# A change to a kernel

A Trainium2 kernel in Tile for eight cores. Each change is traced through the code before it is run; then its result is given, and at the end why.

## The inputs

From the reference program:

~~~python
kernel_name = 'mk_prb_d1_jaxref_r8_7be27f'
_drawn_inputs = setup_float32
def setup_float32(seed: int=0):
    np.random.seed(seed)
    _w = jnp.asarray
    def _L0_attn_setup():
        import jax, jax.numpy as jnp
        import numpy as np
        N, L, D_IN, H, HD, D_OUT = (4, 256, 128, 16, 64, 128)
        DIM = H * HD
        key = jax.random.key(0)
        ks = jax.random.split(key, 5)
        s_in = 1.0 / np.sqrt(D_IN)
        s_d = 1.0 / np.sqrt(DIM)
        return {'data': jax.random.normal(ks[0], (N, L, D_IN), jnp.float32), 'W_qkv': jax.random.uniform(ks[1], (D_IN, 3 * DIM), jnp.float32, -s_in, s_in), 'b_qkv': jax.random.uniform(ks[2], (3 * DIM,), jnp.float32, -s_in, s_in), 'W_out': jax.random.uniform(ks[3], (DIM, D_OUT), jnp.float32, -s_d, s_d), 'b_out': jax.random.uniform(ks[4], (D_OUT,), jnp.float32, -s_d, s_d)}
    _L0_attn_in = _L0_attn_setup()
    def _L0_ffn_setup():
        import jax, jax.numpy as jnp
        import numpy as np
        from jax import lax
        T, B, I, M, O = (32, 64, 128, 128, 128)
        def _xavier(key, shape):
            fan_out, fan_in = shape
            limit = float(np.sqrt(6.0 / (fan_in + fan_out)))
            return jax.random.uniform(key, shape, jnp.float32, -limit, limit)
        key = jax.random.key(0)
        ks = jax.random.split(key, 9)
        x = jax.random.normal(ks[0], (T, B, I), jnp.float32)
        return {'x': x, 'wf': _xavier(ks[1], (M, I)), 'uf': _xavier(ks[2], (M, M)), 'bf': jnp.zeros((M,), jnp.float32), 'wi': _xavier(ks[3], (M, I)), 'ui': _xavier(ks[4], (M, M)), 'bi': jnp.zeros((M,), jnp.float32), 'wc': _xavier(ks[5], (M, I)), 'uc': _xavier(ks[6], (M, M)), 'bc': jnp.zeros((M,), jnp.float32), 'wo': _xavier(ks[7], (O, I)), 'uo': _xavier(ks[8], (O, M)), 'bo': jnp.zeros((O,), jnp.float32), 'in_c': jnp.zeros((M,), jnp.float32)}
    _L0_ffn_in = _L0_ffn_setup()
    _d = {'L0_attn_data': _L0_attn_in['data'], 'L0_attn_W_qkv': _L0_attn_in['W_qkv'], 'L0_attn_b_qkv': _L0_attn_in['b_qkv'], 'L0_attn_W_out': _L0_attn_in['W_out'], 'L0_attn_b_out': _L0_attn_in['b_out'], 'L0_ffn_wf': _L0_ffn_in['wf'], 'L0_ffn_uf': _L0_ffn_in['uf'], 'L0_ffn_bf': _L0_ffn_in['bf'], 'L0_ffn_wi': _L0_ffn_in['wi'], 'L0_ffn_ui': _L0_ffn_in['ui'], 'L0_ffn_bi': _L0_ffn_in['bi'], 'L0_ffn_wc': _L0_ffn_in['wc'], 'L0_ffn_uc': _L0_ffn_in['uc'], 'L0_ffn_bc': _L0_ffn_in['bc'], 'L0_ffn_wo': _L0_ffn_in['wo'], 'L0_ffn_uo': _L0_ffn_in['uo'], 'L0_ffn_bo': _L0_ffn_in['bo'], 'L0_ffn_in_c': _L0_ffn_in['in_c']}
    _x0 = _d['L0_attn_data']
    _d['L0_attn_data'] = jax.random.normal(jax.random.fold_in(jax.random.key(0), 1), (8, 512, 128), dtype=_x0.dtype)
    del _x0
    return _d
def setup_float32(seed=0):
    import zlib
    import numpy as np
    out = dict(_drawn_inputs(seed))
    spreads = {'L0_ffn_bf': (0.0, 0.736),
     'L0_ffn_bi': (0.0, 0.698),
     'L0_ffn_bc': (0.0, 0.1),
     'L0_ffn_bo': (0.0, 0.1),
     'L0_ffn_in_c': (0.0, 0.8)}
    factors = {'L0_attn_W_qkv': 3.775, 'L0_attn_b_out': 3.666}
    for name, (base, spread) in spreads.items():
        noise = np.random.default_rng([zlib.crc32(name.encode()), seed]).standard_normal(out[name].shape)
        drawn = base * np.exp(spread * noise) if base else spread * noise
        out[name] = jnp.asarray(drawn.astype(out[name].dtype))
    for name, factor in factors.items():
        out[name] = (out[name] * factor).astype(out[name].dtype)
    return out
def setup_inputs():
    return {k: jnp.asarray(v).astype(jnp.bfloat16) for k, v in setup_float32(0).items()}
~~~

## The kernel

This version passes the check below.

~~~python
from contextlib import ExitStack
import concourse.bass as bass
from concourse import mybir
from concourse.masks import make_identity
from concourse.replica_groups import get_cc_xor_peer_info
AF = mybir.ActivationFunctionType
ALU = mybir.AluOpType
BF = mybir.dt.bfloat16
F32 = mybir.dt.float32
ET = mybir.EngineType
PSUM = bass.MemoryType.PSUM
ALL8 = [list(range(8))]
RL_MIN, RL_MAX = 2.0**-60, 2.0**60
NP = 8
def input_shard_spec():
    return {"L0_attn_data": (("core_a", "core_b", "hbm"), None, None)}
def kernel(tc, ins, outs):
    nc = tc.nc
    full = lambda h: h[tuple(slice(None) for _ in h.shape)]
    ins = {k: full(v) for k, v in ins.items()}
    out = full(outs[0])
    with ExitStack() as es:
        cp = es.enter_context(tc.tile_pool(name="const", bufs=1))
        wp = es.enter_context(tc.tile_pool(name="work", bufs=2))
        ppool = es.enter_context(tc.tile_pool(name="pp", bufs=4))
        ps_s = es.enter_context(tc.tile_pool(name="ps_s", bufs=2, space=PSUM))
        ps_y = es.enter_context(tc.tile_pool(name="ps_y", bufs=1, space=PSUM))
        ps_m = es.enter_context(tc.tile_pool(name="ps_m", bufs=3, space=PSUM))
        xl = cp.tile([128, 8, 64], BF, name="xl")
        call = cp.tile([128, 8, 64], BF, name="call")
        y_all = [cp.tile([128 if j == 0 else 64, 8, 2, 128], BF, name=f"yall{j}") for j in range(3)]
        ok_all = cp.tile([128, 8, 1], F32, name="ok_all")
        y_redo = cp.tile([128, 8, 512], BF, name="y_redo")
        cc = es.enter_context(
            tc.collective(
                replica_groups=ALL8,
                shared_outs=[xl[:], call[:]] + [y[:] for y in y_all] + [ok_all[:], y_redo[:]],
                sems=7,
            )
        )
        es.enter_context(
            tc.manual_schedule(engines={ET.PE, ET.Activation, ET.DVE, ET.Pool, ET.SP})
        )
        x_sb = cp.tile([128, 4, 128], BF, name="x_sb")
        x_hi = cp.tile([128, 2, 128], BF, name="x_hi")
        w_sb = cp.tile([128, 3072], BF, name="w_sb")
        wout = cp.tile([128, NP, 128], BF, name="wout")
        brow = cp.tile([128, 128], BF, name="brow")
        ffw = cp.tile([128, 8, 128], BF, name="ffw")
        bo_b = cp.tile([128, 128], BF, name="bo_b")
        bout_b = cp.tile([128, 128], BF, name="bout_b")
        ident = cp.tile([128, 128], BF, name="ident")
        zz = cp.tile([128, 512], BF, name="zz")
        V = cp.tile([128, 4, 16, 65], BF, name="V")
        eps = cp.tile([128, 1], F32, name="eps")
        W = ins["L0_attn_W_qkv"]
        w3 = w_sb[:].rearrange("p (k c) -> p k c", k=3)
        W3 = W.rearrange("p (k c) -> p k c", k=3)
        gate_names = ["wf", "wc", "wi", "wo", "uf", "uc", "ui", "uo"]
        nc.sync.dma_start(x_sb[:], ins["L0_attn_data"].flatten().rearrange("(p t d) -> p t d", p=128, t=4))
        nc.sync.dma_start(w3[:, :, 0:256], W3[:, :, 0:256])
        nc.scalar.preload_act_table(AF.Sqrt)
        nc.vector.memset(zz[:], 0.0)
        nc.vector.memset(brow[:], 0.0)
        nc.vector.memset(eps[:], 1e-5)
        make_identity(nc, ident[:])
        nc.sync.dma_start(brow[0:24, :], ins["L0_attn_b_qkv"].rearrange("(r c) -> r c", r=24))
        for j, n in enumerate(["in_c", "bf", "bc", "bi"]):
            (nc.sync, nc.scalar)[j // 2].dma_start(brow[24 + j : 25 + j, :], ins["L0_ffn_" + n].rearrange("(r c) -> r c", r=1))
        for j in (0, 1, 2, 4, 5):
            nc.gpsimd.dma_start(ffw[:, j, :], ins["L0_ffn_" + gate_names[j]])
        nc.gpsimd.memset(V[:, :, :, 64:65], 1.0)
        for j in (3, 6, 7):
            nc.sync.dma_start(ffw[:, j, :], ins["L0_ffn_" + gate_names[j]])
        for k in (2, 1, 0):
            nc.sync.dma_start(w3[:, k, 256:1024], W3[:, k, 256:1024])
        xf = ins["L0_attn_data"].flatten().rearrange("(b p f d) -> f p b d", b=2, p=64, f=4)
        for a in range(2):
            nc.sync.dma_start(x_hi[a * 64 : a * 64 + 64], xf[2 + a])
        for dst, n in ((bo_b, "L0_ffn_bo"), (bout_b, "L0_attn_b_out")):
            nc.sync.dma_start(dst[:], ins[n].rearrange("(r c) -> r c", r=1).to_broadcast([128, 128]))
        wq = lambda hp: w_sb[:, hp * 128 : hp * 128 + 128]
        wk = lambda hp: w_sb[:, 1024 + hp * 128 : 1024 + hp * 128 + 128]
        wv = lambda hp: w_sb[:, 2048 + hp * 128 : 2048 + hp * 128 + 128]
        mm = nc.tensor.matmul
        yac = ps_y.tile([128, 4, 128], F32, name="yac")
        def warm(n, cols=512):
            for j in range(n):
                mm(yac[:].rearrange("p a b -> p (a b)")[:, 0:cols], zz[:, 0:128], zz[:, 0:cols],
                   start=True, stop=True, skip_group_check=True)
        stats = cp.tile([128, 4, 6], F32, name="stats")
        mv = cp.tile([128, 4, 2], F32, name="mv")
        rstd = cp.tile([128, 4], F32, name="rstd")
        sd = cp.tile([128, 4], F32, name="sd")
        xn = cp.tile([128, 4, 128], BF, name="xn")
        xnT = cp.tile([128, 512], BF, name="xnT")
        def ln_stats(h):
            for t in (2 * h, 2 * h + 1):
                nc.vector.bn_stats(stats[:, t, :], x_sb[:, t, :])
            for t in (2 * h, 2 * h + 1):
                nc.vector.bn_aggr(mv[:, t, :], stats[:, t, :])
            sl = slice(2 * h, 2 * h + 2)
            nc.scalar.activation(sd[:, sl], mv[:, sl, 1], AF.Sqrt, bias=eps[:])
        def ln_apply(h):
            sl = slice(2 * h, 2 * h + 2)
            nc.vector.reciprocal(rstd[:, sl], sd[:, sl])
            for t in (2 * h, 2 * h + 1):
                nc.vector.tensor_scalar(
                    xn[:, t, :], x_sb[:, t, :], mv[:, t, 0:1], rstd[:, t : t + 1],
                    op0=ALU.subtract, op1=ALU.mult,
                )
        def ln_transpose(h):
            pt = ps_m.tile([128, 2, 128], BF, name="pt", tag="m")
            for j in range(2):
                nc.tensor.transpose(pt[:, j, :], xn[:, 2 * h + j, :], ident[:])
            return pt
        bcol = cp.tile([128, 28], F32, name="bcol")
        KT_all = cp.tile([128, NP, 512], BF, name="kt")
        QT_all = cp.tile([128, NP, 512], BF, name="qt")
        KT = [KT_all[:, hp, :] for hp in range(NP)]
        QT = [QT_all[:, hp, :] for hp in range(NP)]
        def proj_k(hp):
            ps = ps_m.tile([128, 512], F32, name="pk", tag="m")
            mm(ps[:], wk(hp), xnT[:], start=True, stop=True)
            nc.vector.tensor_scalar(KT[hp], ps[:], bcol[:, 8 + hp : 9 + hp], None, op0=ALU.add)
        def proj_q(hp):
            ps = ps_m.tile([128, 512], F32, name="pq", tag="m")
            mm(ps[:], wq(hp), xnT[:], start=True, stop=True)
            nc.vector.tensor_scalar(QT[hp], ps[:], bcol[:, hp : hp + 1], None, op0=ALU.add)
        def proj_v(hp):
            ps = ps_m.tile([128, 4, 128], F32, name="pvv", tag="m")
            for t in range(4):
                mm(ps[:, t, :], xnT[:, t * 128 : (t + 1) * 128], wv(hp), start=t == 0, stop=t == 3, skip_group_check=True)
            nc.vector.tensor_copy(
                V[:, :, 2 * hp : 2 * hp + 2, 0:64], ps[:].rearrange("p t (h d) -> p t h d", h=2)
            )
        ffT = cp.tile([128, 8, 128], BF, name="ffT")
        def lstm_weights(half):
            p = ps_m.tile([128, 4, 128], BF, name="pw", tag="m")
            for j in range(4):
                nc.tensor.transpose(p[:, j, :], ffw[:, half * 4 + j, :], ident[:])
            nc.vector.tensor_scalar(
                ffT[:, half * 4 : half * 4 + 4 : 2, :], p[:, 0:4:2, :], 0.5, None, op0=ALU.mult
            )
            nc.vector.tensor_copy(ffT[:, half * 4 + 1 : half * 4 + 4 : 2, :], p[:, 1:4:2, :])
        st = [cp.tile([128, 4, 64], F32, name=f"st{i}") for i in range(2)]
        cbf = [cp.tile([128, 64], BF, name=f"cbf{i}") for i in range(2)]
        gb = cp.tile([128, 3, 1], F32, name="gb")
        def lstm_init():
            nc.gpsimd.tensor_copy(st[0][:, 0, :], bcol[:, 24:25].to_broadcast([128, 64]))
            nc.gpsimd.tensor_copy(cbf[0][:], bcol[:, 24:25].to_broadcast([128, 64]))
            nc.gpsimd.tensor_copy(gb[:, 1, :], bcol[:, 26:27])
            nc.gpsimd.tensor_scalar(gb[:, 0::2, 0], bcol[:, 25:28:2], 0.5, None, op0=ALU.mult)
        def lstm_gates(n):
            g = ps_m.tile([128, 3, 64], F32, name="g", tag="m")
            for j in range(3):
                mm(g[:, j, :], ffT[:, j, :], xl[:, n, :], start=j == 0, stop=False, skip_group_check=True)
            for j in range(3):
                mm(g[:, j, :], ffT[:, 4 + j, :], cbf[n % 2][:], start=False, stop=j == 2, skip_group_check=True)
            z = wp.tile([128, 3, 64], F32, name="z")
            nc.vector.tensor_tensor(z[:], g[:], gb[:].to_broadcast([128, 3, 64]), op=ALU.add)
            return z
        def lstm_rest(n, z):
            s, s2 = st[n % 2], st[(n + 1) % 2]
            nc.scalar.activation(s[:, 1:4, :], z[:], AF.Tanh)
            nc.gpsimd.tensor_scalar(s[:, 1::2, :], s[:, 1::2, :], 0.5, 0.5, op0=ALU.mult, op1=ALU.add)
            m = wp.tile([128, 2, 64], F32, name="m")
            nc.gpsimd.tensor_tensor(m[:], s[:, 0::2, :], s[:, 1::2, :], op=ALU.mult)
            nc.gpsimd.tensor_tensor(cbf[(n + 1) % 2][:], m[:, 0, :], m[:, 1, :], op=ALU.add)
            if n < 7:
                nc.gpsimd.tensor_tensor(s2[:, 0, :], m[:, 0, :], m[:, 1, :], op=ALU.add)
        hz = cp.tile([128, 4, 128], F32, name="hz")
        xh = cp.tile([128, 4, 128], F32, name="xh")
        def c_exchange():
            inc = cc.remote_dma_broadcast_einops(
                call[:], cbf[0][:], remote_sem=cc.sems[1], repeat="R p f -> S p R f"
            )
            cc.wait_inc(cc.sems[1], inc, acquire=[call[:]])
        def x_bias():
            for h, x in enumerate((x_sb[:, 0:2], x_hi[:])):
                nc.gpsimd.tensor_tensor(
                    xh[:, 2 * h : 2 * h + 2], x, bout_b[:].unsqueeze(1).to_broadcast([128, 2, 128]), op=ALU.add
                )
        def h_out():
            ps = ps_m.tile([128, 4, 128], F32, name="hps", tag="m")
            cf = call[:].rearrange("p r f -> p (r f)")
            for t in range(4):
                cols = slice(t * 128, t * 128 + 128)
                mm(ps[:, t, :], xnT[:, cols], ffT[:, 3, :], start=t == 0, stop=False, skip_group_check=True)
                mm(ps[:, t, :], cf[:, cols], ffT[:, 7, :], start=False, stop=t == 3, skip_group_check=True)
            nc.vector.tensor_tensor(hz[:], ps[:], bo_b[:].unsqueeze(1).to_broadcast([128, 4, 128]), op=ALU.add)
        def h_tanh():
            nc.scalar.activation(hz[:], hz[:], AF.Tanh)
            nc.gpsimd.tensor_tensor(xh[:], xh[:], hz[:], op=ALU.add)
        OT = cp.tile([128, NP, 512], BF, name="OT")
        P = {}
        def s_tiles(u):
            nt = u[2]
            nk = 4 // nt
            return nk, 128 * nt, 4 // nk
        def qk(u, j):
            hp, t0, _ = u
            nk, nq, _ = s_tiles(u)
            s = ps_s.tile([128, 2, nk, nq], F32, name="s", tag="s")
            for k in range(nk):
                kt = j * nk + k
                for hd in range(2):
                    pr = slice(hd * 64, hd * 64 + 64)
                    mm(
                        s[:, hd, k, :], KT[hp][pr, kt * 128 : (kt + 1) * 128],
                        QT[hp][pr, t0 * 128 : t0 * 128 + nq],
                        start=k == 0, stop=k == nk - 1, skip_group_check=True,
                    )
            return s
        def exp(u, j, s):
            nk, nq, _ = s_tiles(u)
            p = ppool.tile([128, 2, nk, nq], BF, name="p")
            nc.scalar.activation(p[:], s[:], AF.Exp, scale=0.125)
            P[u, j] = p
        PV = {}
        def pv(u, kts=range(4), pool=ps_m, tag="m"):
            hp, t0, nt = u
            if 0 in kts:
                PV[u] = pool.tile([128, 2, 2, 65], F32, name="pvps", tag=tag)
            pv_ps = PV[u]
            nk, _, _ = s_tiles(u)
            for kt in kts:
                for qt in range(nt):
                    for hd in range(2):
                        mm(
                            pv_ps[:, qt, hd, :], P[u, kt // nk][:, hd, kt % nk, qt * 128 : (qt + 1) * 128],
                            V[:, kt, hp * 2 + hd, :], start=(kt == 0 and qt == 0 and hd == 0),
                            stop=(kt == 3 and qt == nt - 1 and hd == 1), skip_group_check=True,
                        )
        O = {}
        rl_all = cp.tile([128, 64, 1], F32, name="rl_all")
        rl_used = [0]
        def norm(u):
            nt = u[2]
            pv_ps = PV[u]
            k = rl_used[0]
            rl_used[0] += 2 * nt
            rl = rl_all[:, k : k + 2 * nt, :].rearrange("p (a b) c -> p a b c", b=2)
            nc.vector.reciprocal(rl, pv_ps[:, 0:nt, :, 64:65])
            o = wp.tile([128, 2, 2, 64], BF, name="o")
            nc.vector.tensor_tensor(
                o[:, 0:nt], pv_ps[:, 0:nt, :, 0:64], rl.to_broadcast([128, nt, 2, 64]), op=ALU.mult
            )
            O[u] = o
        def o_transpose(u, act=False):
            o_evac(u, o_turn(u), act)
        def o_turn(u):
            hp, t0, nt = u
            pt = ps_m.tile([128, 2, 128], BF, name="pto", tag="m")
            for qt in range(nt):
                nc.tensor.transpose(pt[:, qt, :], O[u][:, qt].rearrange("p h d -> p (h d)"), ident[:])
            return pt
        def o_evac(u, pt, act=False):
            hp, t0, nt = u
            dst, src = OT[:, hp, t0 * 128 : (t0 + nt) * 128], pt[:, 0:nt].rearrange("p a b -> p (a b)")
            if act:
                nc.scalar.activation(dst, src, AF.Identity, bias=bcol[:, 16 + hp : 17 + hp])
            else:
                nc.vector.tensor_scalar(dst, src, bcol[:, 16 + hp : 17 + hp], None, op0=ALU.add)
        def y_part(u):
            hp, t0, nt = u
            for t in range(t0, t0 + nt):
                mm(
                    yac[:, t, :], OT[:, hp, t * 128 : (t + 1) * 128], wout[:, hp, :],
                    start=hp == 0 and t == 0, stop=hp == NP - 1, skip_group_check=True,
                )
        y_sb = [cp.tile([128, 2 if j == 0 else 1, 128], BF, name=f"y{j}") for j in range(3)]
        def y_copy(j):
            t0, nt = ((0, 2), (2, 1), (3, 1))[j]
            nc.vector.tensor_tensor(y_sb[j][:], yac[:, t0 : t0 + nt, :], xh[:, t0 : t0 + nt], op=ALU.add)
        def send(js):
            for arm in tc.SwitchCoreId([ET.Pool], n=256):
                r = arm.logical % 8
                peer = get_cc_xor_peer_info(arm.logical, r, node_id_4=arm.node_id_4)
                for j in js:
                    dst = y_all[j][:, r]
                    if j == 0:
                        moves = [(dst.rearrange("p a b -> p (a b)"), y_sb[j][:].rearrange("p a b -> p (a b)"))]
                    else:
                        moves = [(dst[:, a, :], y_sb[j][a * 64 : a * 64 + 64, 0, :]) for a in range(2)]
                    for d, src in moves:
                        cc.remote_dma(
                            d, src, remote_sem=cc.sems[2 + j], pid=peer.peer_pid,
                            routing_id=peer.peer_routing_id, dma_engine_mask=peer.peer_dma_mask,
                        )
                    if r == 0:
                        masks = [
                            get_cc_xor_peer_info(arm.logical + q, q, node_id_4=arm.node_id_4).peer_dma_mask
                            for q in range(8)
                        ]
                        cc.wait_inc(
                            cc.sems[2 + j], len(moves) * sum(bin(m).count("1") for m in masks),
                            acquire=[y_all[j][:]],
                        )
        pid = nc.sync.partition_id()
        def store():
            with tc.If(pid == 0):
                nc.sync.dma_start(out.rearrange("r (p f) o -> p r f o", f=4)[:, :, 0:2, :], y_all[0][:])
                for b in range(2):
                    rows = out[:, b * 256 : b * 256 + 256, :].rearrange("r (p f) o -> p r f o", f=4)
                    nc.sync.dma_start(rows[:, :, 2:4, :], y_all[1 + b][:])
        ones = cp.tile([128, 128], F32, name="ones")
        nc.gpsimd.memset(ones[:], 1.0)
        def all_in_range():
            ok = cp.tile([128, 64], F32, name="ok")
            cnt = cp.tile([128, 1], F32, name="cnt")
            total = cp.tile([128, 1], mybir.dt.int32, name="total")
            rl2 = rl_all[:].rearrange("p a b -> p (a b)")
            nc.vector.tensor_scalar(ok[:], rl2, RL_MIN, None, op0=ALU.is_ge)
            nc.vector.scalar_tensor_tensor(
                ok[:], rl2, RL_MAX, ok[:], op0=ALU.is_le, op1=ALU.mult, accum_out=cnt[:]
            )
            inc = cc.remote_dma_broadcast_einops(
                ok_all[:], cnt[:], remote_sem=cc.sems[5], repeat="R p f -> S p R f"
            )
            cc.wait_inc(cc.sems[5], inc, acquire=[ok_all[:]])
            ps = ps_m.tile([128, 8], F32, name="okps", tag="m")
            mm(ps[:], ones[:], ok_all[:].rearrange("p a b -> p (a b)"), start=True, stop=True)
            with nc.allow_low_precision("counts up to 65536 are exact"):
                nc.vector.tensor_reduce(total[:], ps[:], axis=mybir.AxisListType.X, op=ALU.add)
            return nc.values_load(
                total[0:1, 0:1], engines=(ET.PE, ET.Activation, ET.DVE, ET.Pool, ET.SP), min_val=0, max_val=65536
            )
        def redo():
            yb = ps_s.tile([128, 4, 128], F32, name="yb", tag="s")
            mm(yb[:].rearrange("p a b -> p (a b)"), zz[:, 0:128], zz[:], start=True, stop=False, skip_group_check=True)
            with tc.For_i(0, NP) as hp, tc.For_i(0, 4) as t:
                one = lambda ap: ap.rearrange("p a b -> p (a b)")
                o = wp.tile([128, 128], BF, name="o_r")
                q = wp.tile([128, 128], BF, name="q_r")
                k = wp.tile([128, 512], BF, name="k_r")
                nc.scalar.copy(q[:], one(QT_all[:, bass.ds(hp, 1), bass.ds(t * 128, 128)]))
                nc.scalar.copy(k[:], one(KT_all[:, bass.ds(hp, 1), :]))
                for hd in range(2):
                    pr = slice(hd * 64, hd * 64 + 64)
                    sc = ps_m.tile([128, 512], F32, name="sc", tag="m")
                    mm(sc[:], q[pr, :], k[pr, :], start=True, stop=True)
                    mx = wp.tile([128, 1], F32, name="mx")
                    nc.vector.reduce_max(mx[:], sc[:], axis=mybir.AxisListType.X)
                    nc.vector.tensor_scalar(mx[:], mx[:], -0.125, None, op0=ALU.mult)
                    p = wp.tile([128, 4, 128], BF, name="p_r")
                    nc.scalar.activation(one(p[:]), sc[:], AF.Exp, bias=mx[:], scale=0.125)
                    pt = ps_m.tile([128, 4, 128], BF, name="pt_r", tag="m")
                    for kt in range(4):
                        nc.tensor.transpose(pt[:, kt, :], p[:, kt, :], ident[:])
                    pts = wp.tile([128, 4, 128], BF, name="pts")
                    nc.vector.tensor_copy(pts[:], pt[:])
                    ov = ps_m.tile([128, 65], F32, name="ov", tag="m")
                    for kt in range(4):
                        mm(ov[:], pts[:, kt, :], one(V[:, kt, bass.ds(hp * 2 + hd, 1), :]), start=kt == 0, stop=kt == 3)
                    rs = wp.tile([128, 1], F32, name="rs")
                    nc.vector.reciprocal(rs[:], ov[:, 64:65])
                    nc.vector.tensor_scalar(o[:, pr], ov[:, 0:64], rs[:], None, op0=ALU.mult)
                pt = ps_m.tile([128, 128], BF, name="pto_r", tag="m")
                nc.tensor.transpose(pt[:], o[:], ident[:])
                ot = wp.tile([128, 128], BF, name="ot_r")
                nc.vector.tensor_scalar(ot[:], pt[:], bcol[:, bass.ds(hp + 16, 1)], None, op0=ALU.add)
                mm(
                    one(yb[:, bass.ds(t, 1), :]), ot[:], one(wout[:, bass.ds(hp, 1), :]),
                    start=False, stop=False, skip_group_check=True,
                )
            y_r = cp.tile([128, 512], BF, name="y_r")
            y_r4 = y_r[:].rearrange("p (t o) -> p t o", t=4)
            nc.vector.tensor_tensor(y_r4, yb[:], xh[:], op=ALU.add)
            inc = cc.remote_dma_broadcast_einops(
                y_redo[:], y_r[:], remote_sem=cc.sems[6], repeat="R p f -> S p R f"
            )
            cc.wait_inc(cc.sems[6], inc, acquire=[y_redo[:]])
            yr = y_redo[:].rearrange("p r (t o) -> p r t o", t=4)
            with tc.If(pid == 0):
                rows = out.rearrange("r (p f) o -> p r f o", f=4)
                nc.sync.dma_start(rows[:, :, 0:2, :], yr[:, :, 0:2, :])
                for b in range(2):
                    for a in range(2):
                        nc.sync.dma_start(
                            rows[b * 64 : b * 64 + 64, :, 2 + a, :], yr[a * 64 : a * 64 + 64, :, 2 + b, :]
                        )
        U = [(hp, t0, 2) for hp in range(5) for t0 in (0, 2)]
        U += [(5, 0, 2), (6, 0, 2), (7, 0, 2), (5, 2, 2), (6, 2, 2)]
        TAIL = [(7, 2, 1), (7, 3, 1)]
        K, Q, Vp = proj_k, proj_q, proj_v
        PIECES = {
            0: [(Vp, 0)],
            2: [(K, 2), (Vp, 1)],
            3: [(Q, 2)],
            4: [(Vp, 2), (K, 3)],
            5: [(Q, 3)],
            6: [(Vp, 3), (K, 4)],
            7: [(Q, 4), (K, 5)],
            8: [(Vp, 4), (Q, 5)],
            9: [(K, 6), (Q, 6)],
            10: [(K, 7), (Vp, 5)],
            11: [(Q, 7), (Vp, 6)],
            12: [(Vp, 7)],
        }
        FIRST_STEP, H_SLOT = 1, 12
        def half_proj(ps, w, h):
            mm(ps[:, 0:256], w, xnT[:, h * 256 : h * 256 + 256], start=True, stop=True, skip_group_check=True)
            return ps
        warm(8)
        ln_stats(0)
        ln_stats(1)
        nc.scalar.preload_act_table(AF.Exp)
        ptb = ps_s.tile([128, 128], BF, name="ptb", tag="s")
        ln_apply(0)
        ln_apply(1)
        flat = lambda ap: ap.rearrange("p a b -> p (a b)")
        pt0 = ln_transpose(0)
        nc.tensor.transpose(ptb[:], brow[:], ident[:])
        nc.scalar.copy(bcol[:], ptb[:, 0:28])
        nc.vector.tensor_copy(xnT[:, 0:256], flat(pt0[:]))
        pt1 = ln_transpose(1)
        nc.scalar.copy(
            xnT[:, 256:512].rearrange("k (b a p) -> k a b p", b=2, a=2),
            pt1[:].rearrange("k a (b p) -> k a b p", b=2),
        )
        bank = lambda: ps_m.tile([128, 512], F32, name="half", tag="m")
        add_bias = lambda dst, ps, c: nc.vector.tensor_scalar(dst, ps[:, 0:256], bcol[:, c : c + 1], None, op0=ALU.add)
        act_bias = lambda dst, ps, c: nc.scalar.activation(dst, ps[:, 0:256], AF.Identity, bias=bcol[:, c : c + 1])
        qlo = half_proj(bank(), wq(0), 0)
        klo = half_proj(flat(yac[:]), wk(0), 0)
        act_bias(QT[0][:, 0:256], qlo, 0)
        add_bias(KT[0][:, 0:256], klo, 8)
        inc = cc.remote_dma_broadcast_einops(
            xl[:], xnT[:].rearrange("p (s f) -> p s f", s=8), remote_sem=cc.sems[0],
            rearrange="R P S F -> S P R F",
        )
        cc.wait_inc(cc.sems[0], inc, acquire=[xl[:]])
        nc.gpsimd.dma_start(wout[:], ins["L0_attn_W_out"].rearrange("(c p) o -> p c o", p=128))
        lstm_init()
        khi = half_proj(bank(), wk(0), 1)
        add_bias(KT[0][:, 256:512], khi, 8)
        qhi = half_proj(bank(), wq(0), 1)
        act_bias(QT[0][:, 256:512], qhi, 0)
        lstm_weights(0)
        step = 0
        n_u = len(U)
        for i in range(n_u):
            early = i >= 2 and U[i - 2] == (NP - 1, 0, 2)
            for j in range(2):
                if early and j == 1:
                    o_transpose(U[i - 2])
                if j == 1 and i == 0:
                    proj_k(1)
                    proj_q(1)
                if j == 1 and i == 1:
                    lstm_weights(1)
                exp(U[i], j, qk(U[i], j))
            if early:
                y_part(U[i - 2])
                y_copy(0)
                send([0])
            elif i >= 2:
                o_transpose(U[i - 2])
            pieces = PIECES.get(i, ())
            for f, p in pieces[:1]:
                f(p)
            if i >= 1:
                pv(U[i - 1])
            stepping = i >= FIRST_STEP and step < 8
            if stepping:
                z = lstm_gates(step)
            if i >= 1:
                norm(U[i - 1])
            if stepping:
                lstm_rest(step, z)
                step += 1
                if step == 8:
                    c_exchange()
            if i == H_SLOT - 1:
                x_bias()
            if i == H_SLOT:
                h_out()
                h_tanh()
            if i >= 2 and not early:
                y_part(U[i - 2])
            for f, p in pieces[1:]:
                f(p)
        ua, ub = TAIL
        uy, uz = U[n_u - 2 :]
        exp(ua, 0, qk(ua, 0))
        pv(uz, (0, 1))
        exp(ub, 0, qk(ub, 0))
        pv(uz, (2, 3))
        pt_y = o_turn(uy)
        norm(uz)
        pv(ua)
        norm(ua)
        pt_z = o_turn(uz)
        o_evac(uy, pt_y, act=True)
        o_evac(uz, pt_z)
        pv(ub, pool=ps_s, tag="s")
        o_transpose(ua, act=True)
        y_part(uy)
        y_part(uz)
        norm(ub)
        y_part(ua)
        y_copy(1)
        o_transpose(ub)
        y_part(ub)
        y_copy(2)
        send([1, 2])
        store()
        with tc.If(all_in_range() < 65536):
            redo()
~~~

## The check

Each version is built for the chip and then run in the instruction-level simulator with its race detector on. The run must end, and the outputs must be finite and agree with the reference within bounds. A version can fail by a data race, a semaphore race, a deadlock, NaN or inf, wrong values, a read of memory that it has not written, or a refusal by the build. The simulator fills memory that was never written with NaN and refuses most reads of bytes that still belong to an earlier tile. Tile gives a tile its slot at its first write; tiles of one tag take their slots in the order in which the code first writes them, while other ready work may be reordered; a deadlock over slots is found when the kernel is built. The race detector takes semaphore waits and drains, with what follows from them, as order. Queue order serves between TensorE's matmuls and transposes, except in the row-tile case below; on another engine it does not order a compute instruction's write after an earlier compute instruction's read, whatever the distance. It also counts as data races, when nothing orders them, two engines on one PSUM bank and 32-partition quadrant, reads included; two matmuls from different row tiles of one tiling mode into one bank and quadrant; and two Pool instructions in which different Q7 cores both read or both write the same 16 partitions, the cores being counted from each operand's start partition. A wait on an engine's compute instruction covers its earlier compute instructions. Most reads of SBUF or PSUM bytes last written under another tensor's name are refused, padding included.

## Change 1, to the kernel above

~~~diff
--- before.py
+++ after.py
@@ -139,36 +139,41 @@
             p = ps_m.tile([128, 4, 128], BF, name="pw", tag="m")
             for j in range(4):
                 nc.tensor.transpose(p[:, j, :], ffw[:, half * 4 + j, :], ident[:])
+            w = 1.0 - 0.5 * half
             nc.vector.tensor_scalar(
-                ffT[:, half * 4 : half * 4 + 4 : 2, :], p[:, 0:4:2, :], 0.5, None, op0=ALU.mult
-            )
-            nc.vector.tensor_copy(ffT[:, half * 4 + 1 : half * 4 + 4 : 2, :], p[:, 1:4:2, :])
+                ffT[:, half * 4 : half * 4 + 4 : 2, :], p[:, 0:4:2, :], 0.5 * w, None, op0=ALU.mult
+            )
+            nc.vector.tensor_scalar(
+                ffT[:, half * 4 + 1 : half * 4 + 4 : 2, :], p[:, 1:4:2, :], w, None, op0=ALU.mult
+            )
         st = [cp.tile([128, 4, 64], F32, name=f"st{i}") for i in range(2)]
         cbf = [cp.tile([128, 64], BF, name=f"cbf{i}") for i in range(2)]
         gb = cp.tile([128, 3, 1], F32, name="gb")
         def lstm_init():
-            nc.gpsimd.tensor_copy(st[0][:, 0, :], bcol[:, 24:25].to_broadcast([128, 64]))
-            nc.gpsimd.tensor_copy(cbf[0][:], bcol[:, 24:25].to_broadcast([128, 64]))
+            for c0 in (st[0][:, 0, :], cbf[0][:]):
+                nc.gpsimd.tensor_scalar(c0, bcol[:, 24:25].to_broadcast([128, 64]), 2.0, None, op0=ALU.mult)
             nc.gpsimd.tensor_copy(gb[:, 1, :], bcol[:, 26:27])
             nc.gpsimd.tensor_scalar(gb[:, 0::2, 0], bcol[:, 25:28:2], 0.5, None, op0=ALU.mult)
+        M = {}
+        def new_state(n, dst):
+            m = M[n]
+            nc.gpsimd.scalar_tensor_tensor(dst, m[:, 0, :], 0.5, m[:, 1, :], op0=ALU.mult, op1=ALU.add)
         def lstm_gates(n):
             g = ps_m.tile([128, 3, 64], F32, name="g", tag="m")
+            nc.gpsimd.tensor_copy(g[:], gb[:].to_broadcast([128, 3, 64]))
+            if n:
+                new_state(n - 1, st[n % 2][:, 0, :])
             for j in range(3):
-                mm(g[:, j, :], ffT[:, j, :], xl[:, n, :], start=j == 0, stop=False, skip_group_check=True)
+                mm(g[:, j, :], ffT[:, j, :], xl[:, n, :], start=False, stop=False, skip_group_check=True)
             for j in range(3):
                 mm(g[:, j, :], ffT[:, 4 + j, :], cbf[n % 2][:], start=False, stop=j == 2, skip_group_check=True)
-            z = wp.tile([128, 3, 64], F32, name="z")
-            nc.vector.tensor_tensor(z[:], g[:], gb[:].to_broadcast([128, 3, 64]), op=ALU.add)
-            return z
-        def lstm_rest(n, z):
-            s, s2 = st[n % 2], st[(n + 1) % 2]
-            nc.scalar.activation(s[:, 1:4, :], z[:], AF.Tanh)
-            nc.gpsimd.tensor_scalar(s[:, 1::2, :], s[:, 1::2, :], 0.5, 0.5, op0=ALU.mult, op1=ALU.add)
-            m = wp.tile([128, 2, 64], F32, name="m")
-            nc.gpsimd.tensor_tensor(m[:], s[:, 0::2, :], s[:, 1::2, :], op=ALU.mult)
-            nc.gpsimd.tensor_tensor(cbf[(n + 1) % 2][:], m[:, 0, :], m[:, 1, :], op=ALU.add)
-            if n < 7:
-                nc.gpsimd.tensor_tensor(s2[:, 0, :], m[:, 0, :], m[:, 1, :], op=ALU.add)
+            return g
+        def lstm_rest(n, g):
+            s = st[n % 2]
+            nc.scalar.activation(s[:, 1:4, :], g[:], AF.Tanh)
+            M[n] = wp.tile([128, 2, 64], F32, name="m")
+            nc.gpsimd.scalar_tensor_tensor(M[n][:], s[:, 1::2, :], 1.0, s[:, 0::2, :], op0=ALU.add, op1=ALU.mult)
+            new_state(n, cbf[(n + 1) % 2][:])
         hz = cp.tile([128, 4, 128], F32, name="hz")
         xh = cp.tile([128, 4, 128], F32, name="xh")
         def c_exchange():
@@ -437,7 +442,6 @@
         add_bias(KT[0][:, 256:512], khi, 8)
         qhi = half_proj(bank(), wq(0), 1)
         act_bias(QT[0][:, 256:512], qhi, 0)
-        lstm_weights(0)
         step = 0
         n_u = len(U)
         for i in range(n_u):
@@ -447,6 +451,7 @@
                     o_transpose(U[i - 2])
                 if j == 1 and i == 0:
                     proj_k(1)
+                    lstm_weights(0)
                     proj_q(1)
                 if j == 1 and i == 1:
                     lstm_weights(1)
@@ -462,13 +467,11 @@
                 f(p)
             if i >= 1:
                 pv(U[i - 1])
+                norm(U[i - 1])
             stepping = i >= FIRST_STEP and step < 8
             if stepping:
-                z = lstm_gates(step)
-            if i >= 1:
-                norm(U[i - 1])
-            if stepping:
-                lstm_rest(step, z)
+                g = lstm_gates(step)
+                lstm_rest(step, g)
                 step += 1
                 if step == 8:
                     c_exchange()
~~~

### Trace

1. The diff, hunk by hunk.
- `lstm_weights`: both evacuations become `tensor_scalar` on VectorE, scaled by `0.5 * w` and `w`, with `w = 1.0` for half 0 and `0.5` for half 1. Reads PSUM `p` (tag "m"), writes `ffT`.
- `lstm_init`: `st[0][:, 0, :]` and `cbf[0]` receive 2·in_c through Pool `tensor_scalar`.
- `new_state`: Pool `scalar_tensor_tensor` over `M[n]`, into `st` or `cbf`.
- `lstm_gates`: new `nc.gpsimd.tensor_copy(g[:], gb[:].to_broadcast(...))`, where `g` comes from `ps_m`; the first matmul loses `start=j == 0`; `z` goes away; `g` is returned.
- `lstm_rest`: Tanh reads `g` directly; the affine step on Pool is folded into `scalar_tensor_tensor`.
- Main body: `lstm_weights(0)` moves between `proj_k(1)` and `proj_q(1)` in unit 0; `norm` moves ahead of `lstm_gates`.

2. The scaling algebra. The old state is c; the new one holds C = 2c. Gates f and i are sigmoid(a) = 0.5·tanh(a/2)+0.5. The new `M[n] = (s[1::2] + 1) * s[0::2]`.

In `s`, slot 0 is the state, slot 1 is f, slot 2 is the candidate, slot 3 is i. So `s[:, 1::2]` is (f, i) and `s[:, 0::2]` is (state, candidate). m0 = (tf+1)·C = 2·sig_f·2c = 4·f·c; m1 = (ti+1)·cand = 2·i·cand.

`new_state` gives 0.5·m0 + m1 = 2fc + 2i·cand = 2c'. This agrees with C' = 2c'.

3. Do the recurrent weights undo the factor of two? Half 1 has j = 4..7: uf, uc, ui, uo. Even positions get 0.5·0.5 = 0.25 for uf and ui, which on 2c gives 0.5·u·c. Odd positions get 0.5 for uc and uo, which on 2c gives u·c.

`h_out` multiplies `cf` from `call`, now 2c, by `ffT[:, 7, :]`, now 0.5·uo, so the product is unchanged. Half 0 keeps 0.5 and 1.0. The powers of two are exact in bf16. Does anything else read `call` or `cbf`? `c_exchange` sends `cbf[0]`, and only `h_out` consumes `call`. The scaling is consistent.

4. Initial state: `bcol[:, 24:25].to_broadcast([128, 64])` times 2.0, into float32 and bf16. Both operands are in SBUF: `bcol` and `st`/`cbf` come from `cp`. Pool `tensor_scalar` with an immediate was already used on the `gb` line. That piece closes.

5. The new write into `g`. The line is `nc.gpsimd.tensor_copy(g[:], gb[:].to_broadcast([128, 3, 64]))`. Where does `g` live? `g = ps_m.tile([128, 3, 64], F32, name="g", tag="m")`, and `ps_m = ... tc.tile_pool(name="ps_m", bufs=3, space=PSUM)`. So the output operand is a PSUM tile, and the issuing engine is fixed as `gpsimd`, not `nc.any`, so nothing reroutes it.

The Trainium skill's PSUM page states that GpSimd cannot touch PSUM, having no read or write port there, and that a GpSimd op with a PSUM operand fails the back end's verifier. The other Pool instructions in the printed text keep out of PSUM, among them `make_identity` on `ident`, `lstm_init`, `x_bias`, and the Pool add in `h_tanh`, with `hz` and `xh` from `cp`. Nothing puts `g` elsewhere, so this instruction is illegal at its first trip, i = 1, step = 0, on any schedule.

6. Were the write legal, what would the six matmuls do with the seed? All have `start=False`. By the same page, a matmul without `first_mm` adds where the `has_written` bit is set and overwrites where clear, and engine writes leave the bits alone.

At step 0, the slot's bits depend on which tile last used that bank. With prior tag-"m" tiles such as `pk`, `pq`, `pvv` or `pvps`, each begins with `start=True`, which clears the 2 KiB bank, and then sets the bits on the columns written. `g` covers 192 float32 columns. A 512-column `pk` or `pvv` leaves all 192 set; `pvps` of 2·2·65 = 260 columns also covers them.

A bf16 transpose such as `pto` is different: per the page it clears the bank's bits and did not set its own outputs' bits. If the slot's last user were `pto` or `pw`, the bits over `g` would be clear, and the first input matmul would overwrite the seeded bias, losing it.

7. Slots for that question, at i = 1. With three slots, tag order from unit 0, j = 1: `pk`, `pw` (half 0), `pq`; then `proj_v(0)` as `pvv` from PIECES[0]; unit 1, j = 1: `pw` (half 1); PIECES has no entry for 1; `pv(U[0])` takes `pvps`; then `g`.

In rotation, `pk`=a, `pw`=b, `pq`=c, `pvv`=a, `pw`=b, `pvps`=c, `g`=a: its predecessor would be `pvv`, with bits set. At i = 2: `pto`=b, `pk`=c, `pvps`=a, `g`=b: predecessor `pto`, bits clear, so the bias would be overwritten at step 1. The rotation is only an assumption about which freed slot is taken, but a wrong-values fault would lie behind the illegal operand. It would need a run, which the build precedes.

8. The other new operands. `new_state` and `lstm_rest` run `nc.gpsimd.scalar_tensor_tensor` with `m` in `wp` and outputs in `st`/`cbf`, all SBUF. Does ScalarE read `g` legally? `nc.scalar.activation(s[:, 1:4, :], g[:], AF.Tanh)` reads PSUM, which ScalarE may.

Is `M[n]` live long enough? "m" has two buffers; `new_state(n - 1, ...)` in `lstm_gates(n)` precedes the first write of M[n], and M[n-1] still has its own slot. At the last trip n = 7, no `new_state(7, st)` is issued, while `cbf[8 % 2]` = `cbf[0]` is written for `c_exchange`. These close.

9. The moves. `lstm_weights(0)` in unit 0 still precedes the first `lstm_gates(0)` at i = 1, and `lstm_weights(1)` runs at i = 1, j = 1, before it too, so `ffT[0:3]` and `ffT[4:7]` are written. `norm(U[i - 1])` directly follows `pv(U[i - 1])`, whose `PV` entry exists. No added tag "m" allocation.

10. Weighing. The scaling rewrite and the moves hold. The PSUM seed has two faults: Pool as its writer, certain and found before anything runs, and clear `has_written` bits from transposes, which could appear only in a run. The forecast is that the build refuses the Pool instruction on `g`.

Verdict before the run: the build refuses it (chance of passing: 2 in 100).

### Result

The version was refused by the build.

~~~text
ValueError: I-323 (InstTensorCopy): outs[0], tensor 'g_322', is in PSUM, which the Pool engine (nc.gpsimd) cannot read or write, and the compiler refuses it. Issue this instruction on nc.vector or nc.scalar, or give it a tensor in SBUF
~~~

## Trying a fix

Step 5 found this fault: `g_322` in I-323 is the tile `g` of `lstm_gates`, written by `nc.gpsimd.tensor_copy`. Another engine's copy would still depend on the bits of step 6. A TensorE identity matmul with `start=True` supplies the bias and sets them.

~~~diff
--- before.py
+++ after.py
@@ -150,4 +150,5 @@
         cbf = [cp.tile([128, 64], BF, name=f"cbf{i}") for i in range(2)]
         gb = cp.tile([128, 3, 1], F32, name="gb")
+        gbb = cp.tile([128, 3, 64], BF, name="gbb")
         def lstm_init():
             for c0 in (st[0][:, 0, :], cbf[0][:]):
@@ -155,4 +156,5 @@
             nc.gpsimd.tensor_copy(gb[:, 1, :], bcol[:, 26:27])
             nc.gpsimd.tensor_scalar(gb[:, 0::2, 0], bcol[:, 25:28:2], 0.5, None, op0=ALU.mult)
+            nc.gpsimd.tensor_copy(gbb[:], gb[:].to_broadcast([128, 3, 64]))
         M = {}
         def new_state(n, dst):
@@ -161,5 +163,8 @@
         def lstm_gates(n):
             g = ps_m.tile([128, 3, 64], F32, name="g", tag="m")
-            nc.gpsimd.tensor_copy(g[:], gb[:].to_broadcast([128, 3, 64]))
+            mm(
+                g[:].rearrange("p a b -> p (a b)"), ident[:], gbb[:].rearrange("p a b -> p (a b)"),
+                start=True, stop=False, skip_group_check=True,
+            )
             if n:
                 new_state(n - 1, st[n % 2][:, 0, :])
~~~

The Pool copy now stays in SBUF, and the 192-column matmul clears the bank's bits and sets them over all of `g`, so the six matmuls add. The biases come from bf16 `brow`, and halving is exact barring underflow, so the bf16 seed loses nothing. It costs 384 bytes per partition and no PSUM slot. The remaining risk is the Pool `scalar_tensor_tensor`, which the refused build may not have reached. Chance of passing: 82 in 100.

The patched version was refused by the build.

~~~text
ValueError: I-334: Engine Pool is invalid for TensorScalarPtr instruction. Must be DVE. A scalar_tensor_tensor runs only on the Vector engine (DVE), and the compiler refuses the program. Use nc.vector.scalar_tensor_tensor
~~~

### A second try, on top of the first

The first fault is gone: the message no longer names `g`, and another fault that it hid now shows. I-334 is a `scalar_tensor_tensor` issued on Pool, and the build allows that instruction on DVE only. In code order the first one is in `lstm_rest` at step 0, into `M[n][:]`, after Tanh; right behind it `new_state` issues another into `cbf`, and from step 1 also into `st`. The change set this off by fusing the former Pool `tensor_scalar` and `tensor_tensor` steps; step 8 of the trace judged only where the operands lie. Both printed lines need an engine that has the instruction. `nc.vector` keeps each fusion as written, as `all_in_range` already does, while splitting them on Pool would bring back the steps that the change removed. All their operands are in SBUF and start at partition 0.

~~~diff
--- before.py
+++ after.py
@@ -160,5 +160,5 @@
         def new_state(n, dst):
             m = M[n]
-            nc.gpsimd.scalar_tensor_tensor(dst, m[:, 0, :], 0.5, m[:, 1, :], op0=ALU.mult, op1=ALU.add)
+            nc.vector.scalar_tensor_tensor(dst, m[:, 0, :], 0.5, m[:, 1, :], op0=ALU.mult, op1=ALU.add)
         def lstm_gates(n):
             g = ps_m.tile([128, 3, 64], F32, name="g", tag="m")
@@ -178,5 +178,5 @@
             nc.scalar.activation(s[:, 1:4, :], g[:], AF.Tanh)
             M[n] = wp.tile([128, 2, 64], F32, name="m")
-            nc.gpsimd.scalar_tensor_tensor(M[n][:], s[:, 1::2, :], 1.0, s[:, 0::2, :], op0=ALU.add, op1=ALU.mult)
+            nc.vector.scalar_tensor_tensor(M[n][:], s[:, 1::2, :], 1.0, s[:, 0::2, :], op0=ALU.add, op1=ALU.mult)
             new_state(n, cbf[(n + 1) % 2][:])
         hz = cp.tile([128, 4, 128], F32, name="hz")
~~~

No Pool `scalar_tensor_tensor` is left in the printed code. Every wait of the moved instructions points to something earlier in the code, so VectorE waiting for Tanh closes no cycle, and neither buffers nor slots change. Tile orders the Pool-written first state and the send of `cbf[0]` across engines. The algebra of steps 2 and 3 holds. What remains is a hidden refusal or a numerical bound, both of which look small. Chance of passing: 87 in 100.

The patched version passed the check.

The run confirms that the patched version builds and stays within bounds, with the seed, doubled state and fused steps together; no run tested a hunk alone, and it was not run on a chip. Both patches cure their refusals: TensorE now writes the seed, VectorE runs the fused instructions. Given up are the seed's direct engine write, for one more matmul per step, and Pool's share of the state update, which now queues on VectorE.

## Why change 1 failed

The rule that decides the first refusal is that Pool can neither read nor write PSUM. The message states it, and the Trainium skill's PSUM page agrees. Before the change no Pool instruction touched the gate bank: the bias was added after the matmuls by `nc.vector.tensor_tensor(z[:], g[:], ...)` on VectorE, which may read PSUM, and Pool worked only on `s`, `m`, the states and the biases in SBUF.

The second refusal has a rule of its own: `scalar_tensor_tensor` runs on VectorE only, wherever its operands lie. The second message states it. Before the change Pool updated the state with `tensor_scalar` and `tensor_tensor`, and the one `scalar_tensor_tensor`, in `all_in_range`, was already on `nc.vector`. Fusing the steps while keeping `nc.gpsimd` brought in an instruction that Pool does not have.

On a chip. The build refuses this version, so no program exists and nothing reaches a chip.

The trace in hindsight. Step 5 decided the first refusal, by following `g` to `ps_m` and Pool. Step 8 missed the second: it placed the operands of `nc.gpsimd.scalar_tensor_tensor` and let the lines close without asking whether Pool has that instruction, so step 10 counted too few faults. Steps 6 and 7 named a seed overwritten where `has_written` is clear; no run tested it, and step 7's three-slot rotation is a guess. The patched version does not depend on it, since its seed matmul has `start=True`. Its pass agrees with the scaling of steps 2 and 3.

To carry over. When a change puts an instruction on `nc.gpsimd`, check two things: that no operand's pool is in PSUM, and that Pool has the instruction at all. When matmuls with `start=False` are to add to a nonzero seed, check which instruction last set or cleared that bank's `has_written` bits; a seed written by an identity matmul with `start=True` settles them.
